# A change to a kernel

A Trainium2 kernel in raw Bass. Each change is traced through the code before it is run; then its result is given, and at the end why.

## The inputs

From the reference program:

~~~python
kernel_name = 'mk_prb_d1_jaxref_r8_cccf64'
_drawn_inputs = setup_inputs
def setup_inputs(seed: int=0):
    np.random.seed(seed)
    _w = jnp.asarray
    def _L0_attn_setup():
        import jax, jax.numpy as jnp
        import numpy as np
        HIDDEN = 256
        NUM_HEADS = 16
        Q_A_RANK = 192
        KV_A_RANK = 64
        Q_NOPE = 128
        Q_ROPE = 64
        Q_HEAD = Q_NOPE + Q_ROPE
        V_HEAD = 128
        K_PE = Q_ROPE
        ROPE_THETA = 10000.0
        ROPE_SCALE = 1.0
        EPS = 1e-06
        def rms_norm(x, w):
            var = jnp.mean(jnp.square(x), axis=-1, keepdims=True)
            return x * jax.lax.rsqrt(var + EPS) * w
        def rotate_half(x):
            x1, x2 = jnp.split(x, 2, axis=-1)
            return jnp.concatenate([-x2, x1], axis=-1)
        def apply_rotary(x, cos, sin):
            return x * cos + rotate_half(x) * sin
        key = jax.random.key(seed)
        ks = jax.random.split(key, 9)
        def init(k, shape):
            fan_in = shape[0]
            return (jax.random.normal(k, shape, dtype=jnp.float32) / np.sqrt(fan_in)).astype(jnp.float32)
        B, S = (2, 256)
        return {'h': jax.random.normal(ks[0], (B, S, HIDDEN), dtype=jnp.float32), 'w_q_a': init(ks[1], (HIDDEN, Q_A_RANK)), 'g_q_a': jnp.ones((Q_A_RANK,), dtype=jnp.float32), 'w_q_b': init(ks[2], (Q_A_RANK, NUM_HEADS * Q_HEAD)), 'w_kv_a': init(ks[3], (HIDDEN, KV_A_RANK + K_PE)), 'g_kv_a': jnp.ones((KV_A_RANK,), dtype=jnp.float32), 'w_kv_b': init(ks[4], (KV_A_RANK, NUM_HEADS * (Q_NOPE + V_HEAD))), 'w_o': init(ks[5], (NUM_HEADS * V_HEAD, HIDDEN))}
    _L0_attn_in = _L0_attn_setup()
    def _L0_ffn_setup():
        import jax, jax.numpy as jnp
        import numpy as np
        B, S, H = (2, 128, 256)
        E, K, F = (64, 8, 96)
        CAP = 64
        key = jax.random.key(seed)
        k1, k2, k3, k4, k5 = jax.random.split(key, 5)
        scale_h = 1.0 / np.sqrt(H)
        scale_f = 1.0 / np.sqrt(F)
        return {'hidden_states': jax.random.normal(k1, (B, S, H), jnp.float32), 'router_w': jax.random.normal(k2, (E, H), jnp.float32) * scale_h, 'w_gate': jax.random.normal(k3, (E, H, F), jnp.float32) * scale_h, 'w_up': jax.random.normal(k4, (E, H, F), jnp.float32) * scale_h, 'w_down': jax.random.normal(k5, (E, F, H), jnp.float32) * scale_f}
    _L0_ffn_in = _L0_ffn_setup()
    _d = {'L0_attn_h': _L0_attn_in['h'], 'L0_attn_w_q_a': _L0_attn_in['w_q_a'], 'L0_attn_g_q_a': _L0_attn_in['g_q_a'], 'L0_attn_w_q_b': _L0_attn_in['w_q_b'], 'L0_attn_w_kv_a': _L0_attn_in['w_kv_a'], 'L0_attn_g_kv_a': _L0_attn_in['g_kv_a'], 'L0_attn_w_kv_b': _L0_attn_in['w_kv_b'], 'L0_attn_w_o': _L0_attn_in['w_o'], 'L0_ffn_router_w': _L0_ffn_in['router_w'], 'L0_ffn_w_gate': _L0_ffn_in['w_gate'], 'L0_ffn_w_up': _L0_ffn_in['w_up'], 'L0_ffn_w_down': _L0_ffn_in['w_down']}
    _x0 = _d['L0_attn_h']
    _d['L0_attn_h'] = jax.random.normal(jax.random.fold_in(jax.random.key(seed), 1), (4, 512, 256), dtype=_x0.dtype)
    del _x0
    return _d
def setup_inputs(seed=0):
    import zlib
    import numpy as np
    out = dict(_drawn_inputs(seed))
    spreads = {'L0_attn_g_q_a': (1.0, 0.2), 'L0_attn_g_kv_a': (1.0, 0.2)}
    factors = {}
    for name, (base, spread) in spreads.items():
        noise = np.random.default_rng([zlib.crc32(name.encode()), seed]).standard_normal(out[name].shape)
        drawn = base * np.exp(spread * noise) if base else spread * noise
        out[name] = jnp.asarray(drawn.astype(out[name].dtype))
    for name, factor in factors.items():
        out[name] = (out[name] * factor).astype(out[name].dtype)
    return out
~~~

## The kernel

This version passes the check below. Parts that the changes do not touch are left out, as marked.

~~~python
from contextlib import ExitStack
import concourse.bass as bass
from concourse import mybir
ALU = mybir.AluOpType
ACT = mybir.ActivationFunctionType
AX = mybir.AxisListType
F32 = mybir.dt.float32
F16 = mybir.dt.float16
BF16 = mybir.dt.bfloat16
U32 = mybir.dt.uint32
P = 128
B, S, H = 4, 512, 256
T = B * S
NH, NOPE, ROPE, VD = 16, 128, 64, 128
RQ, RK = 192, 64
E, TOPK, F, CAP = 64, 8, 96, 64
NB = T // P
QB = S // P
HP = NH // 2
NC = H // P
SCALE = float((NOPE + ROPE) ** -0.5)
LN_EPS, RMS_EPS = 1e-5, 1e-6
A_DUP, A_KV, A_PE, A_RT, A_W = RQ, RQ + 64, RQ + 64 + RK, RQ + 64 + RK + ROPE, RQ + 64 + RK + ROPE + E
R_WT, R_ID, R_W = H, H + E, H + E + 1
SLOTS = E * CAP
MROWS = T + CAP
C_COS, C_SIN, C_ID, C_KEY, C_TOK, C_OFF, C_DEF, C_MASK, C_TRI, C_W = (
    0, 256, 512, 640, 704, 720, 721, 722, 850, 978)
IORDER = [3, 2, 1, 0]
UNITS = B * QB
PAIRS = E // 2
NSC = NB * TOPK
# ... lines 33 to 52 left out
def mla_moe_kernel(nc, h, w_q_a, g_q_a, w_q_b, w_kv_a, g_kv_a, w_kv_b, w_o, router_w, w_gate, w_up,
# ... lines 54 to 56 left out
    slots_d = nc.dram_tensor("expert_slots", [SLOTS, R_W], F32, kind="Internal").ap()
    moe_d = nc.dram_tensor("moe_sums", [2 * MROWS, H], F32, kind="Internal").ap()
    with ExitStack() as ctx:
        def sb(name, shape, dt):
            return ctx.enter_context(nc.sbuf_tensor(name, shape, dt))
        def sem(name):
            return ctx.enter_context(nc.semaphore(name))
        qreg = sb("queries", [P, B * HP * 2 * 2 * S], F16)
        Q = qreg[:, :].rearrange("p (b h s l q) -> p b h s l q", b=B, h=HP, s=2, l=2)
        KT = sb("keys_t", [P, 2, T], F16)
        V = sb("values", [P, NB, RK], F32)
        WVO = sb("w_values_out", [P, 2, HP, H], F16)
        cst = sb("constants", [P, C_MASK], F32)
# ... lines 70 to 74 left out
        small = sb("small", [P, 64], F32)
        early = qreg[:, :].bitcast(F32)
        at = [0]
        def room(n):
            a = early[:, at[0]:at[0] + n]
            at[0] += n
            return a
        xnT = room(NC * T).rearrange("p (c t) -> p c t", c=NC)
        x_sb = room(NB * H).rearrange("p (j n) -> p j n", n=H)
        WQ0 = room(NH * RQ).rearrange("p (h n) -> p h n", h=NH)
        WQ1 = room(NH * RQ).rearrange("p (h n) -> p h n", h=NH)
        WKV = room(NH * 256).rearrange("p (h n) -> p h n", h=NH)
        WO = room(NH * H).rearrange("p (h n) -> p h n", h=NH)
        AL = room(NB * A_W).rearrange("p (j n) -> p j n", n=A_W)
        WA = room(NC * A_W).rearrange("p (c n) -> p c n", c=NC)
        rt_row = room(H)
# ... lines 91 to 93 left out
        ve, sd, rs, nt = (room(NB) for _ in range(4))
# ... lines 95 to 100 left out
        den = room(3 * NB).rearrange("p (a j) -> p a j", a=3)
# ... lines 102 to 105 left out
        WT = [KT[:, n, :].bitcast(F32)[:, 0:320] for n in range(2)]
        LR, SEL, EX, KEY = (x_sb.rearrange("p j n -> p (j n)")[:, i * NB * E:(i + 1) * NB * E]
                            .rearrange("p (j e) -> p j e", e=E) for i in range(4))
        ROPA, ROPB = (xnT[:, 0, i * NB * E:(i + 1) * NB * E].rearrange("p (j e) -> p j e", e=E) for i in range(2))
        KR = xnT[:, 1, :].rearrange("p (j n) -> p j n", n=P)
# ... lines 111 to 113 left out
        def lot(n):
            a = work[:, at[0]:at[0] + n]
            at[0] += n
            return a
        WC0 = lot(2 * NH * P // 2).bitcast(F16).rearrange("p (l n) -> p l n", l=2)
        WC1 = lot(NH * P // 2).bitcast(F16)
        QA = lot(4 * T // 2).bitcast(F16).rearrange("p (k t) -> p k t", k=4)
        QR = [lot(512).rearrange("p (h n) -> p h n", h=4) for _ in range(2)]
        RT = [lot(256).rearrange("p (h n) -> p h n", h=4) for _ in range(2)]
        SELB, PREB = (QR[n].rearrange("p h n -> p (h n)").bitcast(BF16).rearrange("p (j e) -> p j e", e=E)
                      for n in range(2))
        rows_at = at[0]
        ROWS = lot(NB * R_W).rearrange("p (j n) -> p j n", n=R_W)
        at[0] = 0
        PR = [lot(2 * S).rearrange("p (s k) -> p s k", s=2) for _ in range(4)]
        PT = [lot(2 * S).rearrange("p (s k) -> p s k", s=2) for _ in range(2)]
        XB = [lot(R_W) for _ in range(2)]
        Y = [lot(H) for _ in range(2)]
        XBT = lot(H).rearrange("p (c n) -> p c n", c=NC)
        EG, D1, RG, GR, HM = (lot(F) for _ in range(5))
        HMT = lot(P)
        WCOL = [lot(1) for _ in range(2)]
        IDX = [lot(1).bitcast(U32) for _ in range(2)]
        assert at[0] <= rows_at
        at[0] = rows_at
        WGU = []
        WD = []
# ... lines 141 to 144 left out
        MA, MB, XR, OUT = ([lot(H) for _ in range(4)] for _ in range(4))
# ... lines 146 to 148 left out
        bank = ctx.enter_context(nc.psum_tensor("psum", [P, 8, 512], F32))
        s_cst, s_wa, s_g, s_whead, s_wo = (sem(n) for n in ("s_cst", "s_wa", "s_g", "s_whead", "s_wo"))
# ... lines 151 to 153 left out
        s_var, s_sd, s_xn, s_xt, s_xte = (sem(n) for n in ("s_var", "s_sd", "s_xn", "s_xt", "s_xte"))
        s_rt, s_rte, s_a, s_al, s_ssq = (sem(n) for n in ("s_rt", "s_rte", "s_a", "s_al", "s_ssq"))
        s_kss, s_rv, s_rsd, s_rr, s_qan = (sem(n) for n in ("s_kss", "s_rv", "s_rsd", "s_rr", "s_qan"))
        s_cb, s_wt, s_wte, s_cmb, s_vo = (sem(n) for n in ("s_cb", "s_wt", "s_wte", "s_cmb", "s_vo"))
        s_hic, s_loc, s_hivo, s_lovo, s_pehi, s_pelo = (
            sem(n) for n in ("s_hic", "s_loc", "s_hivo", "s_lovo", "s_pehi", "s_pelo"))
        s_v, s_kr, s_kt, s_khi, s_klo = (sem(n) for n in ("s_v", "s_kr", "s_kt", "s_khi", "s_klo"))
        s_qa, s_qahi, s_qalo = sem("s_qa"), sem("s_qahi"), sem("s_qalo")
        s_sub, s_ex, s_sel, s_pos, s_dest, s_rows, s_scat = (
            sem(n) for n in ("s_sub", "s_ex", "s_sel", "s_pos", "s_dest", "s_rows", "s_scat"))
        s_proj, s_ropa, s_rope, s_nope, s_qt, s_qhi, s_qlo = (
            sem(n) for n in ("s_proj", "s_ropa", "s_rope", "s_nope", "s_qt", "s_qhi", "s_qlo"))
        s_sc, s_max, s_exp, s_rin, s_nrm = (sem(n) for n in ("s_sc", "s_max", "s_exp", "s_rin", "s_nrm"))
# ... lines 167 to 176 left out
        def unit(u):
            return u // QB, IORDER[u % QB]
        def heads(a, n=NH):
            return a.rearrange("p (h n) -> p h n", h=n)
        def after(eng, semaphore, value):
            if not isinstance(value, int) or value > 0:
                eng.wait_ge(semaphore, value)
        def one(i):
            return bass.ds(i, 1)
        @block.sync
        def _(sp):
            sp.dma_start(cst[:, :], consts[:, 0:C_MASK]).then_inc(s_cst, 16)
            sp.dma_start(late_c, consts[:, C_MASK:C_W]).then_inc(s_cst, 16)
            for g in range(QB):
                sp.dma_start(x_sb[:, 4 * g:4 * g + 4, :], x_d[:, 4 * g:4 * g + 4, :]).then_inc(s_x[g], 16)
            wqa = w_q_a.rearrange("(c p) n -> p c n", p=P)
            sp.dma_start(WA[:, :, 0:RQ], wqa).then_inc(s_wa, 16)
            sp.dma_start(WA[:, :, A_DUP:A_KV], wqa[:, :, P:RQ]).then_inc(s_wa, 16)
            sp.dma_start(WA[:, :, A_KV:A_RT], w_kv_a.rearrange("(c p) n -> p c n", p=P)).then_inc(s_wa, 16)
            sp.dma_start(rt_row[0:E, :], router_w).then_inc(s_wa, 16)
            sp.wait_ge(s_zrow, 2)
            sp.dma_start(slots_d.rearrange("(a p) n -> p a n", p=P),
                         zrow.unsqueeze(1).broadcast_to([P, SLOTS // P, R_W])).then_inc(s_init, 16)
            sp.dma_start(moe_d.rearrange("(a p) n -> p a n", p=P),
                         zrow[:, 0:H].unsqueeze(1).broadcast_to([P, 2 * MROWS // P, H])).then_inc(s_moe0, 16)
            def load_slots(q, p):
                k = q % 2
                sp.dma_start(XB[k], slots_d[bass.ds(p * P, P), :]).then_inc(s_xb[k], 16)
                for e in range(2):
                    sp.dma_start(WCOL[k][e * CAP:(e + 1) * CAP, :],
                                 slots_d[bass.ds(p * P + e * CAP, CAP), bass.ds(p * 2 + (R_WT + e), 1)],
                                 allow_slow_non_contiguous=True)\
                        .then_inc(s_xb[k], 16)
            def load_weights(q, p):
                for g, w in enumerate((w_gate, w_up)):
                    sp.dma_start(WGU[q][:, :, g, :],
                                 w[bass.ds(p * 2, 2), :, :].rearrange("e (p c) f -> p e (c f)", c=NC))\
                        .then_inc(s_w[q], 16)
                sp.dma_start(WD[q][0:F, :, :], w_down[bass.ds(p * 2, 2), :, :].rearrange("e f n -> f e n"))\
                    .then_inc(s_w[q], 16)
            sp.wait_ge(s_scat, 16 * NSC)
            sp.wait_ge(s_qt, 4 * NB)
            load_slots(0, 0)
            load_weights(0, 0)
# ... lines 221 to 223 left out
            def refill(hp, last):
                for q in range(4):
                    p = hp * 4 + q
                    if not last or q < 2:
                        sp.wait_ge(s_y, p + 1)
                        load_slots(q, p + 2)
                    if not last:
                        sp.wait_ge(s_f, p * 4 + 4)
                        load_weights(q, p + 4)
            refill(0, False)
            with sp.Fori(1, HP - 1) as hp:
                refill(hp, False)
            refill(HP - 1, True)
            sp.wait_ge(s_add, 16 * PAIRS)
            sp.wait_ge(s_pv, UNITS * HP)
            moe_v = [moe_d[a * MROWS:a * MROWS + T, :].rearrange("(j p) n -> p j n", p=P) for a in range(2)]
            def load_base(n, j):
                sp.dma_start(XR[n], x_d[:, one(j), :].rearrange("p a n -> p (a n)")).then_inc(s_bl[n], 16)
                for dst, a in ((MA, 0), (MB, 1)):
                    sp.dma_start(dst[n], moe_v[a][:, one(j), :].rearrange("p a n -> p (a n)")).then_inc(s_bl[n], 16)
            def store(n, j):
                sp.wait_ge(s_o, j + 1)
                sp.dma_start(out_d[:, one(j), :].rearrange("p a n -> p (a n)"), OUT[n]).then_inc(s_out[n], 16)
            for n in range(4):
                load_base(n, n)
# ... lines 249 to 252 left out
            for n in range(4):
                store(n, (B - 1) * 4 + n)
            for n in range(4):
                sp.wait_ge(s_out[n], 16 * B)
        @block.gpsimd
        def _(pool):
            pool.memset(onesb[:, :], 1.0).then_inc(s_ones, 1)
            pool.memset(zrow[:, 0:R_ID], 0.0).then_inc(s_zrow, 1)
            pool.wait_ge(s_rr, 1)
            for j in range(NB):
                pool.tensor_scalar(AL[:, j, 0:A_KV], AL[:, j, 0:A_KV], rr[:, 0, j:j + 1], 1.0, ALU.mult,
                                   ALU.mult).then_inc(s_qan, 1)
            pool.wait_ge(s_init, 16)
            pool.wait_ge(s_dest, 1)
            pool.wait_ge(s_rows, 2)
            for j in range(NB):
                for k in range(TOPK):
                    pool.indirect_dma_start(slots_d, bass.IndirectOffsetOnAxis(dest[:, j, k:k + 1], 0),
                                            ROWS[:, j, :], None, bounds_check=SLOTS - 1,
                                            oob_is_err=False).then_inc(s_scat, 16)
            pool.wait_ge(s_moe0, 16)
            def meet(cell):
                pool.tensor_tensor(small[0:1, 32 + cell:33 + cell], cst[0:1, 0:1], cst[0:1, 0:1], ALU.add)
            def norm(g, u):
                _, i = unit(u % UNITS)
                nk = (i + 1) * P
                pool.wait_ge(s_rin, g + 1)
                meet(u % 4)
                for s in range(2):
                    t = PR[u % 4][:, s, 0:nk]
                    last = pool.tensor_scalar(t, t, rinv[:, u % 4, s:s + 1], 1.0, ALU.mult, ALU.mult)
                last.then_inc(s_nrm, 1)
            def add_rows(q, p):
                pool.wait_ge(s_y, p + 1)
                pool.wait_ge(s_idx, p + 1)
                after(pool, s_add, p * 16)
                meet(4 + q)
                pool.indirect_dma_start(moe_d, bass.IndirectOffsetOnAxis(IDX[q % 2], 0), Y[q % 2], None,
                                        bounds_check=2 * MROWS - 1, compute_op=ALU.add).then_inc(s_add, 16)
            for u in range(3):
                norm(u, u)
            def step(hp, last):
                for u in range(UNITS):
                    g = hp * UNITS + u
                    if not last or u + 3 < UNITS:
                        norm(g + 3, u + 3)
                    if u % 4 == 3:
                        add_rows(u // 4, hp * 4 + u // 4)
            step(0, False)
            with pool.Fori(1, HP - 1) as hp:
                step(hp, False)
            step(HP - 1, True)
            def base(n, b):
                pool.wait_ge(s_bl[n], b * 48 + 48)
                pool.tensor_tensor(XR[n], XR[n], MA[n], ALU.add).then_inc(s_base, 1)
                pool.wait_ge(s_base, (b * 4 + n) * 2 + 1)
                pool.tensor_tensor(XR[n], XR[n], MB[n], ALU.add).then_inc(s_base, 1)
            with pool.Fori(0, B) as b:
                for n in range(4):
                    base(n, b)
        @block.scalar
        def _(act):
            act.dma_start(gq[:, 0:1], g_q_a[0:P].unsqueeze(1)).then_inc(s_g, 16)
            act.dma_start(gq[0:RQ - P, 1:2], g_q_a[P:RQ].unsqueeze(1)).then_inc(s_g, 16)
            act.dma_start(gkv, g_kv_a.unsqueeze(0).broadcast_to([P, RK])).then_inc(s_g, 16)
            act.dma_start(WQ0.rearrange("p h n -> p (h n)"), w_q_b[0:P, :]).then_inc(s_whead, 16)
            act.dma_start(WQ1.rearrange("p h n -> p (h n)")[0:RQ - P, :], w_q_b[P:RQ, :]).then_inc(s_whead, 16)
            act.dma_start(WKV.rearrange("p h n -> p (h n)")[0:RK, :], w_kv_b).then_inc(s_whead, 16)
            act.dma_start(WO, w_o.rearrange("(h v) n -> v h n", v=VD)).then_inc(s_wo, 16)
            act.wait_ge(s_rt, 1)
            act.wait_ge(s_wa, 64)
            act.activation(WA[:, :, A_RT:A_W], bank[:, 2, 0:2 * E].rearrange("p (c e) -> p c e", c=NC), ACT.Copy)\
                .then_inc(s_rte, 1)
            for g in range(QB):
                act.wait_ge(s_var, g + 1)
                act.activation(sd[:, 4 * g:4 * g + 4], ve[:, 4 * g:4 * g + 4], ACT.Sqrt).then_inc(s_sd, 1)
            def xt_out(g):
                for c in range(NC):
                    act.wait_ge(s_xt, g * NC + c + 1)
                    act.activation(xnT[:, c, g * S:(g + 1) * S], bank[:, c, :], ACT.Copy).then_inc(s_xte, 1)
            def first_out(j):
                act.wait_ge(s_a, j + 1)
                act.activation(AL[:, j, :], bank[:, 2 + j % 2, 0:A_W], ACT.Copy).then_inc(s_al, 1)
                act.wait_ge(s_al, j + 1)
                if j >= 1:
                    act.wait_ge(s_ssq, j)
                act.activation(sq_junk, AL[:, j, 0:RQ], ACT.Square, accum_out=ssq[:, 0, j:j + 1]).then_inc(s_ssq, 1)
            xt_out(0)
            for g in range(QB):
# ... lines 342 to 345 left out
            act.wait_ge(s_rv, 2)
            act.activation(rsd, rv, ACT.Sqrt).then_inc(s_rsd, 1)
            act.wait_ge(s_sub, 1)
            act.activation(EX, EX, ACT.Exp).then_inc(s_ex, 1)
            act.wait_ge(s_cb, 5)
            act.wait_ge(s_whead, 48)
            act.activation(heads(WC0[:, 0, :])[:, :, 64:P], WQ0[:, :, NOPE:RQ], ACT.Copy,
                           scale=gs[:, 0:1]).then_inc(s_pehi, 1)
# ... lines 354 to 372 left out
            act.wait_ge(s_v, 1)
            act.activation(KR[:, :, 0:RK], V[:, :, :], ACT.Copy).then_inc(s_kr, 1)
            for g in range(QB):
                act.wait_ge(s_kt, g + 1)
# ... lines 377 to 382 left out
            def nope(g, m):
                act.wait_ge(s_ropa, g + 1)
                act.activation(QR[m % 2][:, :, 0:64], bank[:, m % 4, :].rearrange("p (h n) -> p h n", h=4)[:, :, 0:64],
                               ACT.Copy).then_inc(s_nope, 1)
            def q_high(g, b, m):
                act.wait_ge(s_qt, g + 1)
                n, cols = m % 4, slice((m // 4) * P, (m // 4 + 1) * P)
                act.activation(Q[:, one(b), 2 * n:2 * n + 2, :, 0, cols].rearrange("p a h s q -> p (a h s) q"),
                               bank[:, 4 + n, :].rearrange("p (h q) -> p h q", h=4), ACT.Copy).then_inc(s_qhi, 1)
            def queries(b, last):
                for m in range(16):
                    g = b * 16 + m
                    if not last or m + 1 < 16:
                        nope(g + 1, m + 1)
                    q_high(g, b, m)
            act.wait_ge(s_moe0, 16)
            nope(0, 0)
            queries(0, False)
            with act.Fori(1, B - 1) as b:
                queries(b, False)
            queries(B - 1, True)
            def exps(g, u):
                _, i = unit(u % UNITS)
                nk = (i + 1) * P
                act.wait_ge(s_max, g + 1)
                for s in range(2):
                    ins = act.activation(PR[u % 4][:, s, 0:nk], bank[:, 2 * (u % 2) + s, 0:nk], ACT.Exp,
                                         bias=nmax[:, u % 4, s:s + 1], accum_out=sums[:, u % 4, s:s + 1])
                ins.then_inc(s_exp, 1)
            def pt_out(g, u):
                _, i = unit(u % UNITS)
                nk = (i + 1) * P
                act.wait_ge(s_pt[1], g + 1)
                act.activation(PT[u % 2][:, 1, 0:nk], bank[:, 5, 0:nk], ACT.Copy).then_inc(s_pte[1], 1)
            def o_high(g, hp, u):
                b, i = unit(u)
                act.wait_ge(s_pv, g + 1)
                act.activation(Q[:, b, one(hp), 0, 0, i * P:(i + 1) * P].rearrange("p a q -> p (a q)"),
                               bank[:, 6, 0:P], ACT.Copy).then_inc(s_ohi, 1)
            def experts(g, hp, u):
                q, f = u // 4, u % 4
                p = hp * 4 + q
                if f == 0:
                    act.wait_ge(s_f, g + 1)
                    act.activation(XBT.rearrange("p c n -> p (c n)"), bank[:, 7, 0:H], ACT.Copy).then_inc(s_xbt, 1)
                if f == 1:
                    act.wait_ge(s_f, g + 1)
                    act.activation(EG, bank[:, 7, 0:F], ACT.Exp, scale=-1.0).then_inc(s_eg, 1)
                if f == 2:
                    act.wait_ge(s_f, g + 1)
                    act.activation(HMT[0:F, :], bank[0:F, 7, 0:P], ACT.Copy).then_inc(s_hmt, 1)
            act.wait_ge(s_qt, 4 * NB)
            for u in range(3):
                exps(u, u)
            pt_out(0, 0)
            def attend(hp, last):
                for u in range(UNITS):
                    g = hp * UNITS + u
                    if not last or u + 1 < UNITS:
                        pt_out(g + 1, u + 1)
                    if not last or u + 3 < UNITS:
                        exps(g + 3, u + 3)
                    experts(g, hp, u)
                    o_high(g, hp, u)
            attend(0, False)
            with act.Fori(1, HP - 1) as hp:
                attend(hp, False)
            attend(HP - 1, True)
        @block.vector
        def _(dve):
            step = [0]
            def link(ins):
                step[0] += 1
                ins.then_inc(s_dv, 1)
                dve.wait_ge(s_dv, step[0])
# ... lines 458 to 460 left out
            dve.tensor_copy(trib[:, :], late_c[:, P:2 * P]).then_inc(s_cb, 1)
            dve.tensor_copy(zrow[:, R_ID:R_W], cst[:, C_DEF:C_DEF + 1]).then_inc(s_zrow, 1)
            for g in range(QB):
                dve.wait_ge(s_x[g], 16)
# ... lines 465 to 470 left out
                dve.tensor_scalar(ve[:, 4 * g:4 * g + 4], mv[:, 4 * g:4 * g + 4, 1], LN_EPS, None, ALU.add)\
                    .then_inc(s_var, 1)
            def rsqrt(y, root, v, t):
                link(dve.reciprocal(y, root))
                link(dve.tensor_tensor(t, y, y, ALU.mult))
                link(dve.tensor_tensor(t, t, v, ALU.mult))
                link(dve.tensor_scalar(t, t, -0.5, 1.5, ALU.mult, ALU.add))
                return dve.tensor_tensor(y, y, t, ALU.mult)
# ... lines 479 to 530 left out
            link(ins)
            dve.tensor_scalar(dest[:, :, :], K8, -1.0, float(SLOTS), ALU.mult, ALU.add).then_inc(s_dest, 1)
            dve.wait_ge(s_ex, 1)
            link(dve.tensor_reduce(den[:, 0, :], EX, AX.X, ALU.add))
            link(dve.tensor_tensor(EX, EX, SEL, ALU.mult))
            link(dve.tensor_reduce(den[:, 1, :], EX, AX.X, ALU.add))
            link(dve.scalar_tensor_tensor(out=den[:, 2, :], in0=den[:, 0, :], scalar=1e-20, in1=den[:, 1, :],
                                          op0=ALU.mult, op1=ALU.add))
            link(dve.reciprocal(den[:, 0, :], den[:, 2, :]))
            dve.tensor_tensor(ROWS[:, :, R_WT:R_ID], EX, den[:, 0, :].unsqueeze(2).broadcast_to([P, NB, E]),
                              ALU.mult).then_inc(s_rows, 1)
            def low_scaled(dst, src, scale, high):
                return dve.scalar_tensor_tensor(out=dst, in0=src, scalar=scale, in1=high, op0=ALU.mult,
                                                op1=ALU.subtract)
            dve.wait_ge(s_pehi, 2)
            low_scaled(heads(WC0[:, 1, :])[:, :, 64:P], WQ0[:, :, NOPE:RQ], gs[:, 0:1],
                       heads(WC0[:, 0, :])[:, :, 64:P]).then_inc(s_pelo, 1)
# ... lines 548 to 555 left out
                    a = slice(8 * m, 8 * m + 8)
                    dve.wait_ge(s_hic, 2 * m + 2)
                    low_scaled(heads(WC0[:, 1, :])[:, a, 0:64], heads(bank[:, 6, :], 8), gs[:, 0:1],
                               heads(WC0[:, 0, :])[:, a, 0:64]).then_inc(s_loc, 1)
                    low_scaled(heads(WC1)[64:P, a, 0:64], heads(bank[0:64, 7, :], 8), gs[0:64, 1:2],
                               heads(WC1)[0:64, a, 0:64]).then_inc(s_loc, 1)
            kpe = AL[:, :, A_PE:A_RT].rearrange("p (b i) n -> p b i n", i=QB)
            cosk, sink = (cst[:, c:c + 256].rearrange("p (i n) -> p i n", i=QB).unsqueeze(1)
                          .broadcast_to([P, B, QB, ROPE]) for c in (C_COS, C_SIN))
            dve.wait_ge(s_a, NB)
            dve.tensor_tensor(ROPA.rearrange("p (b i) n -> p b i n", i=QB), kpe, cosk, ALU.mult)
            for n in range(2):
                o = 32 * n
                ins = dve.tensor_tensor(ROPB.rearrange("p (b i) n -> p b i n", i=QB)[:, :, :, o:o + 32],
                                        kpe[:, :, :, 32 - o:64 - o], sink[:, :, :, o:o + 32], ALU.mult)
            link(ins)
            dve.tensor_tensor(KR[:, :, RK:P], ROPA, ROPB, ALU.add).then_inc(s_kr, 1)
            for g in range(QB):
                dve.wait_ge(s_khi, g + 1)
                cols = slice(g * S, (g + 1) * S)
                dve.tensor_tensor(KT[:, 1, cols], bank[:, g % 2, :], KT[:, 0, cols], ALU.subtract).then_inc(s_klo, 1)
            for g in range(QB):
                for c in range(2):
# ... lines 579 to 583 left out
            def rotate(g, m):
                i = (m // 4) % QB
                pe = heads(bank[:, m % 4, :], 4)[:, :, 64:P]
                qr, tmp = QR[m % 2], RT[m % 2]
                cos, sin = (cst[:, c + i * 64:c + (i + 1) * 64].unsqueeze(1).broadcast_to([P, 4, ROPE])
                            for c in (C_COS, C_SIN))
                halves = "p h (a n) -> p h a n"
                dve.wait_ge(s_proj, g + 1)
                after(dve, s_qt, g - 1)
                dve.tensor_tensor(qr[:, :, 64:P], pe, cos, ALU.mult)
                dve.tensor_tensor(tmp.rearrange(halves, a=2), pe.rearrange(halves, a=2)[:, :, ::-1, :],
                                  sin.rearrange(halves, a=2), ALU.mult).then_inc(s_ropa, 1)
                dve.wait_ge(s_ropa, g + 1)
                dve.tensor_tensor(qr[:, :, 64:P], qr[:, :, 64:P], tmp, ALU.add).then_inc(s_rope, 1)
            def q_low(g, b, m):
                dve.wait_ge(s_qhi, g + 1)
                n, cols = m % 4, slice((m // 4) * P, (m // 4 + 1) * P)
                q = [Q[:, one(b), 2 * n:2 * n + 2, :, l, cols].rearrange("p a h s q -> p (a h s) q") for l in range(2)]
                dve.tensor_tensor(q[1], heads(bank[:, 4 + n, :], 4), q[0], ALU.subtract).then_inc(s_qlo, 1)
            def queries(b, last):
                for m in range(16):
                    g = b * 16 + m
                    if not last or m + 1 < 16:
                        rotate(g + 1, m + 1)
                    q_low(g, b, m)
            rotate(0, 0)
            queries(0, False)
            with dve.Fori(1, B - 1) as b:
                queries(b, False)
            queries(B - 1, True)
            def row_max(g, u):
                _, i = unit(u % UNITS)
                dve.wait_ge(s_sc, g + 1)
                x = 2 * (u % 2)
                dve.tensor_reduce(nmax[:, u % 4, :], bank[:, x:x + 2, 0:(i + 1) * P], AX.X, ALU.max, negate=True)\
                    .then_inc(s_max, 1)
            def recip(g, u):
                dve.wait_ge(s_exp, g + 1)
                dve.reciprocal(rinv[:, u % 4, :], sums[:, u % 4, :]).then_inc(s_rin, 1)
            def pt_out(g, u):
                _, i = unit(u % UNITS)
                nk = (i + 1) * P
                dve.wait_ge(s_pt[0], g + 1)
                dve.tensor_copy(PT[u % 2][:, 0, 0:nk], bank[:, 4, 0:nk]).then_inc(s_pte[0], 1)
            def o_low(g, hp, u):
                b, i = unit(u)
                dve.wait_ge(s_ohi, g + 1)
                o = [Q[:, b, one(hp), 0, l, i * P:(i + 1) * P].rearrange("p a q -> p (a q)") for l in range(2)]
                dve.tensor_tensor(o[1], bank[:, 6, 0:P], o[0], ALU.subtract).then_inc(s_olo, 1)
            def experts(g, hp, u):
                q, f = u // 4, u % 4
                p = hp * 4 + q
                if f == 0:
                    after(dve, s_add, p * 16 - 16)
                    dve.wait_ge(s_xb[q % 2], (hp * 2 + q // 2) * 48 + 48)
                    dve.tensor_tensor(IDX[q % 2], XB[q % 2][:, R_ID:R_W], cst[:, C_OFF:C_OFF + 1], ALU.add)\
                        .then_inc(s_idx, 1)
                if f == 1:
                    dve.wait_ge(s_eg, p + 1)
                    dve.tensor_scalar(D1, EG, 1.0, None, ALU.add).then_inc(s_hd, 1)
                    dve.wait_ge(s_hd, p * 3 + 1)
                    dve.reciprocal(RG, D1).then_inc(s_hd, 1)
                    dve.wait_ge(s_hd, p * 3 + 2)
                    dve.tensor_tensor(GR, bank[:, 7, 0:F], RG, ALU.mult).then_inc(s_hd, 1)
                    dve.wait_ge(s_hd, p * 3 + 3)
                    dve.tensor_tensor(HM, bank[:, 7, F:2 * F], GR, ALU.mult).then_inc(s_hm, 1)
                if f == 3:
                    dve.wait_ge(s_f, g + 1)
                    dve.tensor_scalar(Y[q % 2], bank[:, 7, 0:H], WCOL[q % 2], None, ALU.mult).then_inc(s_y, 1)
            for u in range(3):
                row_max(u, u)
                recip(u, u)
            pt_out(0, 0)
            def attend(hp, last):
                for u in range(UNITS):
                    g = hp * UNITS + u
                    if not last or u + 3 < UNITS:
                        row_max(g + 3, u + 3)
                    if not last or u + 1 < UNITS:
                        pt_out(g + 1, u + 1)
                    if not last or u + 3 < UNITS:
                        recip(g + 3, u + 3)
                    experts(g, hp, u)
                    o_low(g, hp, u)
            attend(0, False)
            with dve.Fori(1, HP - 1) as hp:
                attend(hp, False)
            attend(HP - 1, True)
            def finish(b, n):
                j = b * 4 + n
                dve.wait_ge(s_fin, j + 1)
                dve.wait_ge(s_base, j * 2 + 2)
                after(dve, s_out[n], b * 16)
                dve.tensor_tensor(OUT[n], bank[:, n, 0:H], XR[n], ALU.add).then_inc(s_o, 1)
            for n in range(4):
                finish(0, n)
# ... lines 680 to 683 left out
        def _(pe):
            pe.wait_ge(s_cst, 32)
            pe.wait_ge(s_wa, 64)
            for c in range(NC):
                ins = pe.transpose(bank[:, 2, c * E:(c + 1) * E], rt_row[0:E, c * P:(c + 1) * P], ident[0:E, 0:E])
            ins.then_inc(s_rt, 1)
            def x_t(g):
                pe.wait_ge(s_xn, g + 1)
                for c in range(NC):
                    if g >= 1:
                        pe.wait_ge(s_xte, (g - 1) * NC + c + 1)
                    for n in range(4):
                        ins = pe.transpose(bank[:, c, n * P:(n + 1) * P], ROWS[:, 4 * g + n, c * P:(c + 1) * P], ident)
                    ins.then_inc(s_xt, 1)
            def first(j):
                pe.wait_ge(s_xte, (j // 4 + 1) * NC)
                if j >= 2:
                    pe.wait_ge(s_al, j - 1)
                for c in range(NC):
                    ins = pe.matmul(bank[:, 2 + j % 2, 0:A_W], xnT[:, c, j * P:(j + 1) * P], WA[:, c, :],
                                    start=(c == 0), stop=(c == NC - 1))
                ins.then_inc(s_a, 1)
# ... lines 706 to 723 left out
            def head_t(hd):
                if hd >= 2:
                    pe.wait_ge(s_wte, hd - 1)
                o = bank[:, 4 + hd % 2, :]
                pe.transpose(o[:, 0:P], WQ0[:, hd, 0:NOPE], ident)
                pe.transpose(o[:, P:RQ], WQ1[0:64, hd, 0:NOPE], ident[0:64, 0:64])
                pe.transpose(o[:, RQ:256], WKV[0:64, hd, 0:NOPE], ident[0:64, 0:64])
                pe.transpose(o[:, 256:320], WKV[0:64, hd, NOPE:256], ident[0:64, 0:64]).then_inc(s_wt, 1)
# ... lines 732 to 772 left out
            def project(g, b, m):
                j = b * 4 + m // 4
                n = m % 4
                after(pe, s_nope, g - 3)
                w = [WC0[:, 0, n * S:(n + 1) * S], WC0[:, 1, n * S:(n + 1) * S], WC1[:, n * S:(n + 1) * S]]
                for k, (a, c) in enumerate(((0, 0), (0, 1), (1, 0), (2, 2), (3, 2))):
                    x = QA[:, a, bass.ds(j * P, P)]
                    ins = pe.matmul(bank[:, n, :], x, w[c], start=(k == 0), stop=(k == 4))
                ins.then_inc(s_proj, 1)
            def q_t(g, m):
                pe.wait_ge(s_rope, g + 1)
                pe.wait_ge(s_nope, g + 1)
                after(pe, s_qlo, g - 3)
                for k in range(4):
                    ins = pe.transpose(bank[:, 4 + m % 4, k * P:(k + 1) * P], QR[m % 2][:, k, :], ident)
                ins.then_inc(s_qt, 1)
            def queries(b, last):
                for m in range(16):
                    g = b * 16 + m
                    if not last or m + 2 < 16:
                        project(g + 2, b if m + 2 < 16 else b + 1, (m + 2) % 16)
                    q_t(g, m)
# ... lines 795 to 804 left out
            def scores(g, hp, u):
                b, i = unit(u)
                nk = (i + 1) * P
                after(pe, s_exp, g - 1)
                for s in range(2):
                    o = bank[:, 2 * (u % 2) + s, :]
                    q = [Q[:, b, one(hp), s, l, i * P:nk].rearrange("p a q -> p (a q)") for l in range(2)]
                    k = [KT[:, l, b * S:b * S + nk] for l in range(2)]
                    pe.matmul(o[:, 0:nk], q[0], k[0], start=True, stop=False)
                    pe.matmul(o[:, 0:nk], q[0], k[1], start=False, stop=False)
                    pe.matmul(o[:, 0:nk], q[1], k[0], start=False, stop=False)
                    ins = pe.matmul(o[:, i * P:nk], identb[:, :], maskb[:, :], start=False, stop=True)
                ins.then_inc(s_sc, 1)
            def probs_t(g, u):
                _, i = unit(u)
                pe.wait_ge(s_nrm, g + 1)
                for s in range(2):
                    after(pe, s_pte[s], g)
                    for k in range(i + 1):
                        ins = pe.transpose(bank[:, 4 + s, k * P:(k + 1) * P], PR[u % 4][:, s, k * P:(k + 1) * P], ident)
                    ins.then_inc(s_pt[s], 1)
            def values(g, u):
                b, i = unit(u)
                for s in range(2):
                    pe.wait_ge(s_pte[s], g + 1)
                after(pe, s_olo, g)
                for k in range(i + 1):
                    for s in range(2):
                        ins = pe.matmul(bank[64 * s:64 * s + 64, 6, 0:P], V[:, b * QB + k, :],
                                        PT[u % 2][:, s, k * P:(k + 1) * P], start=(k == 0), stop=(k == i))
                ins.then_inc(s_pv, 1)
            def experts(g, hp, u):
                q, f = u // 4, u % 4
                p = hp * 4 + q
                if f == 0:
                    pe.wait_ge(s_xb[q % 2], (hp * 2 + q // 2) * 48 + 48)
                    after(pe, s_y, p)
                    for c in range(NC):
                        ins = pe.transpose(bank[:, 7, c * P:(c + 1) * P], XB[q % 2][:, c:H:NC], ident)
                if f == 1:
                    pe.wait_ge(s_xbt, p + 1)
                    pe.wait_ge(s_w[q], hp * 48 + 48)
                    for c in range(NC):
                        for e in range(2):
                            r = 64 * e
                            ins = pe.matmul(bank[r:r + 64, 7, 0:2 * F].rearrange("p (g n) -> p g n", g=2),
                                            XBT[:, c, r:r + 64], WGU[q][:, e, :, c * F:(c + 1) * F],
                                            start=(c == 0), stop=(c == NC - 1))
                if f == 2:
                    pe.wait_ge(s_hm, p + 1)
                    ins = pe.transpose(bank[0:F, 7, 0:P], HM, ident)
                if f == 3:
                    pe.wait_ge(s_hmt, p + 1)
                    for e in range(2):
                        r = 64 * e
                        ins = pe.matmul(bank[r:r + 64, 7, 0:H], HMT[0:F, r:r + 64], WD[q][0:F, e, :], start=True,
                                        stop=True)
                ins.then_inc(s_f, 1)
            pe.wait_ge(s_nope, 4 * NB)
            pe.wait_ge(s_qlo, 4 * NB)
            for u in range(3):
                scores(u, 0, u)
            probs_t(0, 0)
            def attend(hp, last):
                for u in range(UNITS):
                    g = hp * UNITS + u
                    if not last or u + 3 < UNITS:
                        scores(g + 3, hp if u + 3 < UNITS else hp + 1, (u + 3) % UNITS)
                    if not last or u + 1 < UNITS:
                        probs_t(g + 1, (u + 1) % UNITS)
                    experts(g, hp, u)
                    values(g, u)
            attend(0, False)
            with pe.Fori(1, HP - 1) as hp:
                attend(hp, False)
            attend(HP - 1, True)
            def project_out(b, n):
                after(pe, s_o, b * 4 + n - 3)
                for hp in range(HP):
                    o = [Q[:, one(b), hp, 0, l, n * P:(n + 1) * P].rearrange("p a q -> p (a q)") for l in range(2)]
                    for k, (x, w) in enumerate(((0, 0), (0, 1), (1, 0))):
                        ins = pe.matmul(bank[:, n, 0:H], o[x], WVO[:, w, hp, :], start=(hp == 0 and k == 0),
                                        stop=(hp == HP - 1 and k == 2))
                ins.then_inc(s_fin, 1)
# ... lines 889 to 895 left out
_INS = ['L0_attn_h', 'L0_attn_w_q_a', 'L0_attn_g_q_a', 'L0_attn_w_q_b', 'L0_attn_w_kv_a', 'L0_attn_g_kv_a',
        'L0_attn_w_kv_b', 'L0_attn_w_o', 'L0_ffn_router_w', 'L0_ffn_w_gate', 'L0_ffn_w_up', 'L0_ffn_w_down']
_OUTS = [((B, S, H), 'float32')]
def kernel(**inputs):
# ... lines 900 to 905 left out
    for name in _INS:
        a = _np.ascontiguousarray(inputs[name])
        arrays[f"in_{name}_dram"] = a
        args.append(nc.dram_tensor(f"in_{name}_dram", a.shape, _mybir.dt.from_np(a.dtype), kind="ExternalInput").ap())
    arrays["constants_dram"] = table()
    args.append(nc.dram_tensor("constants_dram", (P, C_W), F32, kind="ExternalInput").ap())
    for i, (shape, dtype) in enumerate(_OUTS):
        dt = _mybir.dt.from_np(_np.dtype(dtype))
        args.append(nc.dram_tensor(f"out_{i}_dram", shape, dt, kind="ExternalOutput").ap())
# ... lines 915 to 919 left out
~~~

## The check

Each version is built for the chip and then run in the instruction-level simulator with its race detector on. The run must end, and the outputs must be finite and agree with the reference within bounds. A version can fail by a data race, a semaphore race, a deadlock, NaN or inf, wrong values, a read of memory that it has not written, or a refusal by the build. The simulator fills memory that was never written with NaN and refuses most reads of bytes that still belong to an earlier tile.

## Change 1, to the kernel above

~~~diff
--- before.py
+++ after.py
@@ -157,6 +157,8 @@
         s_cb, s_wt, s_wte, s_cmb, s_vo = (sem(n) for n in ("s_cb", "s_wt", "s_wte", "s_cmb", "s_vo"))
         s_hic, s_loc, s_hivo, s_lovo, s_pehi, s_pelo = (
             sem(n) for n in ("s_hic", "s_loc", "s_hivo", "s_lovo", "s_pehi", "s_pelo"))
+        s_warm = sem("s_warm")
+        s_ropk, s_den, s_rowsw = sem("s_ropk"), sem("s_den"), sem("s_rowsw")
         s_v, s_kr, s_kt, s_khi, s_klo = (sem(n) for n in ("s_v", "s_kr", "s_kt", "s_khi", "s_klo"))
         s_qa, s_qahi, s_qalo = sem("s_qa"), sem("s_qahi"), sem("s_qalo")
         s_sub, s_ex, s_sel, s_pos, s_dest, s_rows, s_scat = (
@@ -189,11 +191,10 @@
             sp.dma_start(late_c, consts[:, C_MASK:C_W]).then_inc(s_cst, 16)
             for g in range(QB):
                 sp.dma_start(x_sb[:, 4 * g:4 * g + 4, :], x_d[:, 4 * g:4 * g + 4, :]).then_inc(s_x[g], 16)
-            wqa = w_q_a.rearrange("(c p) n -> p c n", p=P)
-            sp.dma_start(WA[:, :, 0:RQ], wqa).then_inc(s_wa, 16)
-            sp.dma_start(WA[:, :, A_DUP:A_KV], wqa[:, :, P:RQ]).then_inc(s_wa, 16)
-            sp.dma_start(WA[:, :, A_KV:A_RT], w_kv_a.rearrange("(c p) n -> p c n", p=P)).then_inc(s_wa, 16)
-            sp.dma_start(rt_row[0:E, :], router_w).then_inc(s_wa, 16)
+            sp.dma_start(WQ0.rearrange("p h n -> p (h n)"), w_q_b[0:P, :]).then_inc(s_whead, 16)
+            sp.dma_start(WQ1.rearrange("p h n -> p (h n)")[0:RQ - P, :], w_q_b[P:RQ, :]).then_inc(s_whead, 16)
+            sp.dma_start(WKV.rearrange("p h n -> p (h n)")[0:RK, :], w_kv_b).then_inc(s_whead, 16)
+            sp.dma_start(WO, w_o.rearrange("(h v) n -> v h n", v=VD)).then_inc(s_wo, 16)
             sp.wait_ge(s_zrow, 2)
             sp.dma_start(slots_d.rearrange("(a p) n -> p a n", p=P),
                          zrow.unsqueeze(1).broadcast_to([P, SLOTS // P, R_W])).then_inc(s_init, 16)
@@ -256,15 +257,31 @@
                 sp.wait_ge(s_out[n], 16 * B)
         @block.gpsimd
         def _(pool):
+            pool.memset(small[:, 40:41], 1.0).then_inc(s_warm, 1)
             pool.memset(onesb[:, :], 1.0).then_inc(s_ones, 1)
             pool.memset(zrow[:, 0:R_ID], 0.0).then_inc(s_zrow, 1)
             pool.wait_ge(s_rr, 1)
             for j in range(NB):
                 pool.tensor_scalar(AL[:, j, 0:A_KV], AL[:, j, 0:A_KV], rr[:, 0, j:j + 1], 1.0, ALU.mult,
                                    ALU.mult).then_inc(s_qan, 1)
+            kpe = AL[:, :, A_PE:A_RT].rearrange("p (b i) n -> p b i n", i=QB)
+            cosk, sink = (cst[:, c:c + 256].rearrange("p (i n) -> p i n", i=QB).unsqueeze(1)
+                          .broadcast_to([P, B, QB, ROPE]) for c in (C_COS, C_SIN))
+            pool.wait_ge(s_a, NB)
+            pool.tensor_tensor(ROPA.rearrange("p (b i) n -> p b i n", i=QB), kpe, cosk, ALU.mult).then_inc(s_ropk, 1)
+            for n in range(2):
+                o = 32 * n
+                pool.tensor_tensor(ROPB.rearrange("p (b i) n -> p b i n", i=QB)[:, :, :, o:o + 32],
+                                   kpe[:, :, :, 32 - o:64 - o], sink[:, :, :, o:o + 32], ALU.mult).then_inc(s_ropk, 1)
+            pool.wait_ge(s_ropk, 3)
+            pool.tensor_tensor(KR[:, :, RK:P], ROPA, ROPB, ALU.add).then_inc(s_kr, 1)
+            pool.wait_ge(s_den, 1)
+            pool.tensor_tensor(ROWS[:, :, R_WT:R_ID], EX, den[:, 0, :].unsqueeze(2).broadcast_to([P, NB, E]),
+                               ALU.mult).then_inc(s_rowsw, 1)
             pool.wait_ge(s_init, 16)
             pool.wait_ge(s_dest, 1)
-            pool.wait_ge(s_rows, 2)
+            pool.wait_ge(s_rows, 1)
+            pool.wait_ge(s_rowsw, 1)
             for j in range(NB):
                 for k in range(TOPK):
                     pool.indirect_dma_start(slots_d, bass.IndirectOffsetOnAxis(dest[:, j, k:k + 1], 0),
@@ -312,20 +329,23 @@
                     base(n, b)
         @block.scalar
         def _(act):
+            act.dma_start(rt_row[0:E, :], router_w).then_inc(s_wa, 16)
+            wqa = w_q_a.rearrange("(c p) n -> p c n", p=P)
+            act.dma_start(WA[:, :, 0:RQ], wqa).then_inc(s_wa, 16)
+            act.dma_start(WA[:, :, A_DUP:A_KV], wqa[:, :, P:RQ]).then_inc(s_wa, 16)
+            act.dma_start(WA[:, :, A_KV:A_RT], w_kv_a.rearrange("(c p) n -> p c n", p=P)).then_inc(s_wa, 16)
+            act.wait_ge(s_warm, 1)
+            act.activation(small[:, 40:41], small[:, 40:41], ACT.Sqrt)
             act.dma_start(gq[:, 0:1], g_q_a[0:P].unsqueeze(1)).then_inc(s_g, 16)
             act.dma_start(gq[0:RQ - P, 1:2], g_q_a[P:RQ].unsqueeze(1)).then_inc(s_g, 16)
             act.dma_start(gkv, g_kv_a.unsqueeze(0).broadcast_to([P, RK])).then_inc(s_g, 16)
-            act.dma_start(WQ0.rearrange("p h n -> p (h n)"), w_q_b[0:P, :]).then_inc(s_whead, 16)
-            act.dma_start(WQ1.rearrange("p h n -> p (h n)")[0:RQ - P, :], w_q_b[P:RQ, :]).then_inc(s_whead, 16)
-            act.dma_start(WKV.rearrange("p h n -> p (h n)")[0:RK, :], w_kv_b).then_inc(s_whead, 16)
-            act.dma_start(WO, w_o.rearrange("(h v) n -> v h n", v=VD)).then_inc(s_wo, 16)
+            for g in range(QB):
+                act.wait_ge(s_var, g + 1)
+                act.activation(sd[:, 4 * g:4 * g + 4], ve[:, 4 * g:4 * g + 4], ACT.Sqrt).then_inc(s_sd, 1)
             act.wait_ge(s_rt, 1)
             act.wait_ge(s_wa, 64)
             act.activation(WA[:, :, A_RT:A_W], bank[:, 2, 0:2 * E].rearrange("p (c e) -> p c e", c=NC), ACT.Copy)\
                 .then_inc(s_rte, 1)
-            for g in range(QB):
-                act.wait_ge(s_var, g + 1)
-                act.activation(sd[:, 4 * g:4 * g + 4], ve[:, 4 * g:4 * g + 4], ACT.Sqrt).then_inc(s_sd, 1)
             def xt_out(g):
                 for c in range(NC):
                     act.wait_ge(s_xt, g * NC + c + 1)
@@ -438,11 +458,11 @@
             def attend(hp, last):
                 for u in range(UNITS):
                     g = hp * UNITS + u
+                    experts(g, hp, u)
                     if not last or u + 1 < UNITS:
                         pt_out(g + 1, u + 1)
                     if not last or u + 3 < UNITS:
                         exps(g + 3, u + 3)
-                    experts(g, hp, u)
                     o_high(g, hp, u)
             attend(0, False)
             with act.Fori(1, HP - 1) as hp:
@@ -536,9 +556,7 @@
             link(dve.tensor_reduce(den[:, 1, :], EX, AX.X, ALU.add))
             link(dve.scalar_tensor_tensor(out=den[:, 2, :], in0=den[:, 0, :], scalar=1e-20, in1=den[:, 1, :],
                                           op0=ALU.mult, op1=ALU.add))
-            link(dve.reciprocal(den[:, 0, :], den[:, 2, :]))
-            dve.tensor_tensor(ROWS[:, :, R_WT:R_ID], EX, den[:, 0, :].unsqueeze(2).broadcast_to([P, NB, E]),
-                              ALU.mult).then_inc(s_rows, 1)
+            dve.reciprocal(den[:, 0, :], den[:, 2, :]).then_inc(s_den, 1)
             def low_scaled(dst, src, scale, high):
                 return dve.scalar_tensor_tensor(out=dst, in0=src, scalar=scale, in1=high, op0=ALU.mult,
                                                 op1=ALU.subtract)
@@ -559,17 +577,6 @@
                                heads(WC0[:, 0, :])[:, a, 0:64]).then_inc(s_loc, 1)
                     low_scaled(heads(WC1)[64:P, a, 0:64], heads(bank[0:64, 7, :], 8), gs[0:64, 1:2],
                                heads(WC1)[0:64, a, 0:64]).then_inc(s_loc, 1)
-            kpe = AL[:, :, A_PE:A_RT].rearrange("p (b i) n -> p b i n", i=QB)
-            cosk, sink = (cst[:, c:c + 256].rearrange("p (i n) -> p i n", i=QB).unsqueeze(1)
-                          .broadcast_to([P, B, QB, ROPE]) for c in (C_COS, C_SIN))
-            dve.wait_ge(s_a, NB)
-            dve.tensor_tensor(ROPA.rearrange("p (b i) n -> p b i n", i=QB), kpe, cosk, ALU.mult)
-            for n in range(2):
-                o = 32 * n
-                ins = dve.tensor_tensor(ROPB.rearrange("p (b i) n -> p b i n", i=QB)[:, :, :, o:o + 32],
-                                        kpe[:, :, :, 32 - o:64 - o], sink[:, :, :, o:o + 32], ALU.mult)
-            link(ins)
-            dve.tensor_tensor(KR[:, :, RK:P], ROPA, ROPB, ALU.add).then_inc(s_kr, 1)
             for g in range(QB):
                 dve.wait_ge(s_khi, g + 1)
                 cols = slice(g * S, (g + 1) * S)
@@ -605,7 +612,9 @@
                     g = b * 16 + m
                     if not last or m + 1 < 16:
                         rotate(g + 1, m + 1)
-                    q_low(g, b, m)
+                    if m > 0:
+                        q_low(g - 1, b, m - 1)
+                q_low(b * 16 + 15, b, 15)
             rotate(0, 0)
             queries(0, False)
             with dve.Fori(1, B - 1) as b:
@@ -657,13 +666,13 @@
             def attend(hp, last):
                 for u in range(UNITS):
                     g = hp * UNITS + u
+                    experts(g, hp, u)
                     if not last or u + 3 < UNITS:
                         row_max(g + 3, u + 3)
                     if not last or u + 1 < UNITS:
                         pt_out(g + 1, u + 1)
                     if not last or u + 3 < UNITS:
                         recip(g + 3, u + 3)
-                    experts(g, hp, u)
                     o_low(g, hp, u)
             attend(0, False)
             with dve.Fori(1, HP - 1) as hp:
@@ -868,11 +877,11 @@
             def attend(hp, last):
                 for u in range(UNITS):
                     g = hp * UNITS + u
+                    experts(g, hp, u)
                     if not last or u + 3 < UNITS:
                         scores(g + 3, hp if u + 3 < UNITS else hp + 1, (u + 3) % UNITS)
                     if not last or u + 1 < UNITS:
                         probs_t(g + 1, (u + 1) % UNITS)
-                    experts(g, hp, u)
                     values(g, u)
             attend(0, False)
             with pe.Fori(1, HP - 1) as hp:
~~~

### Trace

1. Hunks in order.
 - New semaphores `s_warm`, `s_ropk`, `s_den`, `s_rowsw`.
 - SP: the `WA`/`rt_row` loads leave, and the `WQ0`, `WQ1`, `WKV`, `WO` loads arrive (`s_whead`, `s_wo`).
 - Pool: memset of `small[:, 40:41]`; key rotation into `ROPA`, `ROPB`, `KR` (`s_ropk`, `s_kr`); weight columns of `ROWS` from `EX` and `den` (`s_den`, `s_rowsw`). The `s_rows` wait goes from 2 to 1.
 - ACT: the `WA`/`rt_row` loads arrive, a warm Sqrt is added, the weight loads leave, and the `sd` loop moves before the router copy.
 - ACT, DVE and PE `attend`: `experts(g, hp, u)` moves to the front (bank 7).
 - DVE: the `ROWS` multiply and key rotation are removed, and `q_low` runs one step later (banks 4 to 7).

2. Moved DMAs. `s_wa` still receives four increments of 16, and the printed waits are for 64. `s_whead` receives three, and the printed wait is 48. Only the full count is used, as the Trainium skill's page "DMA: Bandwidth & Descriptors" requires. The destinations are first written here. Closed on the printed waits.

3. Warm Sqrt. Pool writes `small[:, 40:41]`, and ACT waits `s_warm` 1 and rewrites it in place. `meet` uses columns 32 to 39. The other users of `small` are in left-out lines. Nothing printed collides.

4. ACT order. Can the `sd` loop before the router copy deadlock? `s_var` comes from DVE after `s_x[g]` and statistics. The printed tail of that loop waits on nothing from the router copy. PE transposes the router after `s_cst` and `s_wa` and does not depend on `sd`. The lines that use `s_rte` are left out. No cycle is printed.

5. Key rotation on Pool. `kpe` reads `AL`, written by ACT. Pool has waited `s_rr` 1, and `s_rr` follows the root `rsd`, computed from sums of squares over parts of every `AL[:, j, :]`, with the middle links partly left out. `ROPA` and `KR` overlay `xnT`, read by PE in `first(j)`, and `pool.wait_ge(s_a, NB)` covers this. Three increments of `s_ropk` are waited as 3 before the add. Each operand is SBUF, so GPSIMD may touch it. `s_kr` still gets one increment from ACT and one from this add, two in all. The PE wait is left out.

6. Weight columns. `EX` is finished by the linked multiply by `SEL`; the reciprocal into `den[:, 0, :]` follows and increments `s_den`. Pool waits 1, so its reads see both. `ROWS[:, :, R_WT:R_ID]` is scattered only after `s_rowsw` 1. With the printed increment removed, the old total of 2 on `s_rows` leaves 1, in a left-out line. The producer side is ordered.

7. The other side: who overwrites `EX` and `den`, and what makes that engine wait for Pool's read? `early = qreg[:, :].bitcast(F32)`. `xnT` takes NC*T = 4096 floats, so `x_sb` starts at 4096. `EX` is slice 2 of NB*E = 1024 floats: 4096 + 2048 = 6144, up to 7168. In fp16 elements that is 12288 to 14336. In `Q` the strides are b 8·2·2·512 = 16384 and h 2048. So `EX` is exactly `Q[:, b=0, h=6]`.

8. First writer there. `q_high(g, b, m)` writes `Q[:, one(b), 2 * n:2 * n + 2, :, 0, cols]` with n = m % 4. At b = 0, m = 3, n = 3, heads 6 and 7 are written, columns 0 to 127 of both s halves. That lies inside `EX`. m = 7, 11 and 15 write the other columns, and DVE's `q_low` writes the l = 1 half.

9. Waits in front of that write. ACT prints `act.wait_ge(s_moe0, 16)`, met by an SP DMA that depends on `s_zrow` only. `nope` waits `s_ropa` (DVE), and `q_high` waits `s_qt` (PE). PE's `q_t` waits `s_rope`, `s_nope`, `s_qlo`, and `project` waits `s_nope`. The last Pool signal able to reach these is `s_kr`, issued before `pool.wait_ge(s_den, 1)` and the `EX` read. `s_rowsw` is waited only by Pool itself. `s_scat` follows the read, but its printed wait is on SP, before `load_slots`, which gates expert loads and not the query phase.

10. Did the old code have that order? There the reader of `EX` was DVE, before `rotate(0, 0)` on the same engine, so `s_ropa` and `s_rope` carried it to ACT and PE. Moving the read removes that path. `s_den` points from DVE to Pool only, and DVE goes on without a return wait. Could a left-out line of ACT or PE wait on `s_scat`? Those lines are unchanged. SP's separate `s_scat` and `s_qt` waits suggest that `s_qt` does not imply it. `s_rowsw` is new and cannot occur there.

11. `den` has the same fault further on. It follows `AL`, which begins at 22528 and takes 16·448 = 7168, so `den` lies above 29696 floats, in the b = 3 part of `Q` (from 24576). Pool's read of it is equally unordered with the b = 3 writes.

12. `q_low` delay. At iteration g DVE does `rotate(g + 1)`, then `q_low(g - 1)`. At g = 0 there is no `q_low`; at g = 5, `q_low(4)`; at m = 15, `q_low(14)` and `q_low(15)`. `q_t(g)` needs `s_qlo` ≥ g − 3, that is `q_low(g - 4)`, done at iteration g − 3, while `rotate(g)` is at g − 1. `q_high(g - 1)` needs its own `s_qt` g and, from `nope(g)` ahead of it on ACT, `s_ropa` g + 1. No cycle, and bank 4 + m % 4 stays guarded by `s_qlo`.

13. `experts` first. f = 0: PE waits `s_y` p, given at the previous DVE step. f = 1: PE needs `s_xbt` from ACT's previous step; DVE needs `s_eg` from ACT's current first operation. f = 2 and 3 use `s_hm` and `s_hmt` likewise. `scores(g + 3)` needs `s_exp` g + 2, from ACT step g − 2. `probs_t(g + 1)` needs norm and recip of g + 1, from step g − 2. All point backwards, bank 7 hands over by the same semaphores, and `PT`/`PR` reuse still passes through PE order.

14. Weighing. Queue moves, the `q_low` delay and the `experts` order close on printed waits. The Pool multiply reading `EX` is unordered with ACT's writes to `Q[:, 0, 6]` (and `den` with b = 3). In time Pool may well read early, so values may be right, but nothing orders the pair and the race detector is on. The forecast is a data race on the `queries` buffer; the remaining doubt is a wait in a left-out line.

Verdict before the run: it fails with a data race (chance of passing: 13 in 100).

### Result

The version failed with a data race.

~~~text
RaceCondition: Single-core race (core 0)
WRITE(queries) without proper synchronization with prior op READ(queries) which is Pool instruction #29, but this WRITE is only synchronized with Pool instructions through #28.
Prior Instruction I-458 :  PL TensorTensor wait:S[s_den]>=1 out=[dt.float32@work_set+8960:[[13840, 128], [321, 16], [1, 64]]] in=[dt.float32@queries_set+6144:[[32768, 128], [1, 1024]], dt.float32@queries_set+31780:[[32768, 128], [1, 16], [0, 64]]] op=AluOpType.mult  update:S[s_rowsw]++1
Current Instruction I-1470 : ACT Activation wait:S[s_qt]>=4 out=[dt.float16@queries_set+12288:[[65536, 128], [1024, 4], [1, 128]]] in=[dt.float32@psum_set+3584:[[4096, 128], [1, 512]], 0, 1, 0] func=ActivationFunctionType.Copy  update:S[s_qhi]++1
~~~

## Trying a fix

Steps 7 to 10 found this fault: Pool #29 (I-458) reads `EX` at float 6144, and I-1470 writes fp16 element 12288 of the same bytes, ordered only through #28. ACT must wait for `s_rowsw` before its first `q_high`. That also covers `den`, step 11.

~~~diff
--- before.py
+++ after.py
@@ -417,4 +417,5 @@
                     q_high(g, b, m)
             act.wait_ge(s_moe0, 16)
+            act.wait_ge(s_rowsw, 1)
             nope(0, 0)
             queries(0, False)
~~~

The multiply that reads `EX` and `den` raises `s_rowsw` once, so the wait for 1 puts every `q_high` after both reads, and `q_low` follows through `s_qhi`. Pool reaches that multiply on `s_rr`, `s_a` and `s_den`, whose printed producers need nothing from ACT's query phase, so no cycle appears. What remains is a second fault in the changed expert order or a left-out user of `small`; that risk looks small. Chance of passing: 88 in 100.

The patched version passed the check.

The pass confirms that one wait in front of `nope(0, 0)` removes the race that stopped the run, and that the moved work before and after it runs clean in the simulator; the patched version was not run on a chip. The patch cures the fault and keeps the whole change. It orders more than the race needs: `nope(0, 0)` and `q_high` for m = 0 to 2 touch neither `EX` nor `den`, yet they now wait too. No other printed place needs mending.

## Why change 1 failed

The deciding rule is the check's: a write must be synchronized with the prior read of the same bytes, and a wait inside the reading engine by itself gives no order to another engine.

Before the change DVE made this read ahead of `rotate(0, 0)`, so program order on DVE and then `s_ropa` and `s_rope` carried it to ACT and PE.

The Trainium skill's page "Trainium Architecture — The Big Picture" calls unsynced concurrent access to the same memory a real hazard, so a chip could scatter wrong expert weights if Pool were late (not run).

The trace in hindsight. The forecast was right, and steps 7 to 10 decided it. One sentence of step 8 is too wide: of the heads 6 and 7 written at m = 3, only head 6 lies inside `EX`, while head 7 begins at element 14336, in `KEY`. The collision it predicts stands. Step 10 reasoned from SP's two waits that no left-out line orders ACT after the read; the message settles that for the write it names. Step 11's lower bound for `den` agrees with the offset 31780 in the message. No run showed that race by itself, and in the patched version the same wait covers it. Steps 4, 5 and 6 leaned in part on left-out lines for `s_rte`, `s_rr`, the PE wait on `s_kr` and the remaining `s_rows` increment. The pass raises no objection to them in the simulator, nor to steps 12 and 13, though no run tested those hunks alone.

To carry over. When a read moves to another engine, and its buffer is an overlay that a later phase overwrites, look for an order, by a chain of waits or an explicit drain, that leads from the new reader's completion to the first overwriter. The old reader's program order may have been the only protection.
